# A change to a kernel

A Trainium2 kernel in raw Bass. Each change is traced through the code before it is run; then its result is given, and at the end why.

## The inputs

From the reference program:

~~~python
kernel_name = 'mk_gnn_preln_d4_gnn_r32_c6fd5d'
~~~

The reference program's inputs, by name, type and shape:

~~~text
x: float32 [3125, 64]
src: int32 [103125]
dst: int32 [103125]
edge_attr_64: float32 [103125, 64]
edge_attr_64_n2: float32 [103125, 64]
edge_type_8: int32 [103125]
edge_weight: float32 [103125]
L0_gnn_W_self: float32 [2, 64, 64]
L0_gnn_W_neigh: float32 [2, 64, 64]
L0_gnn_b_neigh: float32 [2, 64]
L1_gnn_a_mu0: float32 [64]
L1_gnn_a_ls0: float32 [64]
L1_gnn_a_mu1: float32 [64]
L1_gnn_a_ls1: float32 [64]
L1_gnn_W0: float32 [64, 64]
L1_gnn_b0: float32 [64]
L1_gnn_W1: float32 [64, 64]
L1_gnn_b1: float32 [64]
L2_gnn_W1l: float32 [64, 320]
L2_gnn_b1l: float32 [320]
L2_gnn_W1r: float32 [64, 320]
L2_gnn_b1r: float32 [320]
L2_gnn_att1: float32 [5, 64]
L2_gnn_bias1: float32 [64]
L2_gnn_W2l: float32 [64, 320]
L2_gnn_b2l: float32 [320]
L2_gnn_W2r: float32 [64, 320]
L2_gnn_b2r: float32 [320]
L2_gnn_att2: float32 [5, 64]
L2_gnn_bias2: float32 [64]
L2_gnn_Wfc: float32 [64, 64]
L2_gnn_bfc: float32 [64]
L3_gnn_W1: float32 [8, 64, 64]
L3_gnn_Q1: float32 [8, 64, 4]
L3_gnn_K1: float32 [8, 64, 4]
L3_gnn_b1: float32 [64]
L3_gnn_W2: float32 [8, 64, 64]
L3_gnn_Q2: float32 [8, 64, 4]
L3_gnn_K2: float32 [8, 64, 4]
L3_gnn_b2: float32 [64]
~~~

## The kernel

This version passes the check below. Parts that the changes do not touch are left out, as marked.

~~~python
import concourse.bass as bass
from concourse import mybir
from concourse.alu_op_type import AluOpType as ALU
from contextlib import ExitStack
F32 = mybir.dt.float32
BF16 = mybir.dt.bfloat16
I32 = mybir.dt.int32
ACT = mybir.ActivationFunctionType
AX = mybir.AxisListType.X
P = 128
N = 3125
E = 103125
D = 64
BN = 125
# ... lines 15 to 17 left out
NT = 7
NS = NT * P
EP = 125
HALF = 8
U = 2 * HALF
# ... lines 23 to 25 left out
BANK = 512
R = 8
HA = 5
HR = 4
# ... lines 30 to 33 left out
FAR = -1e30
SRC, SRC_TYPE, BLOCK, DLOC, WEIGHT, SRC_LO, SRC_HI, TYPE = range(8)
assert NCH * C >= E + NB * C and NCH % U == 0 and NS >= NCH
def build(nc, io, out):
    ctx = ExitStack()
    with ctx:
        phase = [0]
        def sb(name, shape, dt=F32, stack=ctx):
            return stack.enter_context(nc.sbuf_tensor(f"{name}_{phase[0]}", shape, dt))
# ... lines 43 to 60 left out
        pos = sb("pos", [P, P])
# ... lines 62 to 104 left out
        with st:
# ... lines 106 to 123 left out
            be = sb("be", [P, 2, NT], F32, st)
# ... lines 125 to 147 left out
            with nc.Block() as block:
# ... lines 149 to 215 left out
                def _(pe):
# ... lines 217 to 220 left out
                    for k in range(2):
                        last = nc.tensor.transpose(ps_row[0:NT, k * P:(k + 1) * P], be[:, k, :], ident[:, :])
                    last.then_inc(s_rowsT, 1)
                    pe.wait_ge(s_slotA, 1)
                    for a in range(NREC):
                        if a >= 2:
                            pe.wait_ge(s_slotC, a - 1)
                        for t in range(NT):
                            last = nc.tensor.transpose(ps_turn[:, a % 2, t * P:(t + 1) * P], fin[:, a, t, :], ident[:, :])
                        last.then_inc(s_slotT, 1)
                @block.scalar
                def _(act):
                    act.wait_ge(s_rowsT, 1)
                    nc.scalar.activation(rows7[:, :, :], ps_row[0:NT, 0:2 * P].rearrange("t (k c) -> t k c", k=2),
                                         ACT.Copy).then_inc(s_rowsC, 1)
                    for a in range(NREC):
# ... lines 237 to 240 left out
                        nc.scalar.activation(dest, ps_turn[:, a % 2, 0:NS].rearrange("p (g e) -> p g e", e=HALF), ACT.Copy).then_inc(s_slotC, 1)
                    act.wait_ge(s_x, 16 * 39)
                    for k in (1, 3):
                        last = nc.scalar.activation(e_ls[:, k, :], e_ls[:, k, :], ACT.Exp)
                    last.then_inc(s_slotC, 1)
# ... lines 246 to 329 left out
        def norm(act, dve, part_of, st_tiles):
# ... lines 331 to 339 left out
            link(v.tensor_tensor(cen[:, :, :], X[:, :, :], mean[:, :].unsqueeze(2).to_broadcast([BN, NB, D]), ALU.subtract))
# ... lines 341 to 345 left out
            link(v.tensor_tensor(cen[:, :, :], cen[:, :, :], var[:, :].unsqueeze(2).to_broadcast([BN, NB, D]), ALU.mult))
# ... lines 347 to 361 left out
        class Counted:
            def __init__(self, name, credit=0):
                self.sem, self.base, self.credit = sem(name), 0, credit
            def at(self, n):
                return self.base + self.credit + n
            def over(self, n):
                self.base += self.credit + n
        staged = [Counted(f"staged_{h}") for h in range(2)]
        gathered = [Counted(f"gathered_{j}") for j in range(U)]
# ... lines 371 to 379 stand in the diff
        z_made = Counted("z_made", 2)
        self_kept = Counted("self_scores_kept", 2)
        leaky_made = Counted("leaky_made")
        pool_seen = sem("pool_saw_stage")
        sp_seen = sem("sp_saw_stash")
        pe_seen = sem("pe_saw_stage")
# ... lines 386 to 393 left out
        def stage_half(sp, stage, i, h, others=()):
            sp.wait_ge(chunk_done.sem, chunk_done.at((i - 1) * U + HALF * (h + 1)))
# ... lines 396 to 401 left out
        def gather_loop(pool, stage, G, width, table, field):
            with pool.Fori(0, TURNS) as i:
                for h in range(2):
                    pool.wait_ge(staged[h].sem, staged[h].at(16 * i + 16))
                    pool.sem_inc(pool_seen, 1)
                    for j in range(HALF * h, HALF * (h + 1)):
                        pool.indirect_dma_start(G[:, j, 0:width], None, table,
                                                bass.IndirectOffsetOnAxis(stage[:, h, field, j % HALF:j % HALF + 1], 0)
# ... lines 410 to 416 stand in the diff
                nc.tensor.matmul(ps[:, k * BANK:(k + 1) * BANK], zero[:, 0:P], zero[:, :], start=True, stop=True)
        def sum_chunk(ps_sum, S, j, M, width, block):
            return nc.tensor.matmul(ps_sum[0:BN, bass.ds(block * P, width)], S[:, j, :], M,
                                    start=False, stop=True, skip_group_check=True)
        def sums(ps_sum, width):
            return ps_sum[0:BN, 0:NB * P].rearrange("p (b f) -> p b f", f=P)[:, :, 0:width]
        def once(name):
            return sem(f"{name}_{phase[0]}")
        dense_ready = Counted("dense_ready")
        turned_b = Counted("blocks_turned")
        copied_b = Counted("blocks_copied")
        multiplied_b = Counted("blocks_multiplied")
        taken_b = Counted("blocks_taken")
        def dense(cat, k, pieces, take, before=None, after=None, sp_program=None, between=None, act_between=None):
            phase[0] += 1
            es = ExitStack()
            with es:
# ... lines 434 to 436 left out
                with nc.Block() as block:
# ... lines 438 to 451 left out
                    def _(pe):
# ... lines 453 to 458 left out
                        for b in range(NB):
# ... lines 460 to 464 left out
                            for n, w in enumerate(pieces):
                                last = nc.tensor.matmul(ps_o[0:BN, b % 2, n, 0:w.shape[1]], catT[0:k, b % 2, 0:BN], w,
                                                        start=True, stop=True)
                            last.then_inc(multiplied_b.sem, 1)
                    @block.scalar
                    def _(act):
                        for b in range(NB):
# ... lines 472 to 474 left out
                            nc.scalar.activation(catT[0:k, b % 2, 0:BN], ps_t[0:k, b % 2, 0:BN], ACT.Copy).then_inc(copied_b.sem, 1)
# ... lines 476 to 496 left out
        def weighted_sums(SUM, hist):
            phase[0] += 1
            es = ExitStack()
            with es:
                stage = sb("stage", [P, 2, R, HALF], I32, es)
                stage_f = stage[:, :, :, :].bitcast(F32)
                G = sb("gathered_rows", [P, U, D], F32, es)
                M = sb("messages", [P, U, D + 1], F32, es)
                S = sb("onehots", [P, U, BN], F32, es)
# ... lines 506 to 509 left out
                ps_sum = pb("ps_sum", [P, 7 * BANK], F32, es)
# ... lines 511 to 513 left out
                with nc.Block() as block:
# ... lines 515 to 528 left out
                    def _(pool):
                        gather_loop(pool, stage, G, D, node_table, SRC)
                    @block.scalar
                    def _(act):
                        with act.Fori(0, TURNS) as i:
                            for h in range(2):
                                act.wait_ge(staged[h].sem, staged[h].at(16 * i + 16))
                                for j in range(HALF * h, HALF * (h + 1)):
                                    act.wait_ge(gathered[j].sem, gathered[j].at(16 * i + 16))
                                    nc.scalar.activation(M[:, j, 0:D], G[:, j, :], ACT.Copy,
                                                         scale=stage_f[:, h, WEIGHT, j % HALF:j % HALF + 1]).then_inc(msg_made.sem, 1)
                    @block.vector
                    def _(dve):
                        v = nc.vector
                        v.memset(zero[:, :], 0.0)
                        v.memset(M[:, :, D:D + 1], 1.0).then_inc(ready, 1)
                        with dve.Fori(0, TURNS) as i:
                            for h in range(2):
                                dve.wait_ge(staged[h].sem, staged[h].at(16 * i + 16))
                                if hist:
                                    for tile, field, w in ((Lo, SRC_LO, P), (Hi, SRC_HI, NB)):
                                        v.tensor_tensor(tile[:, HALF * h:HALF * (h + 1), :],
                                                        pos[:, 0:w].unsqueeze(1).to_broadcast([P, HALF, w]),
                                                        stage_f[:, h, field, :].unsqueeze(2).to_broadcast([P, HALF, w]), ALU.is_equal)
                                make_onehots(S, i, h).then_inc(onehot_made.sem, 1)
                        dve.wait_ge(finished, 1)
                        if hist:
                            v.tensor_copy(HIST[:, :], ps_hist[:, 0:NB]).then_inc(hist_made, 1)
                        link(v.tensor_copy(SUM[:, :, :], sums(ps_sum, D + 1)))
                        if hist:
# ... lines 559 to 565 stand in the diff
                        with pe.Fori(0, TURNS) as i:
                            for j in range(U):
                                h = j // HALF
                                if j % HALF == 0:
                                    pe.wait_ge(staged[h].sem, staged[h].at(16 * i + 16))
                                    pe.sem_inc(pe_seen, 1)
# ... lines 572 to 578 left out
                                pe.wait_ge(msg_made.sem, msg_made.at(i * U + j + 1))
                                sum_chunk(ps_sum, S, j, M[:, j, :], D + 1, at[j % 4]).then_inc(chunk_done.sem, 1)
# ... lines 581 to 584 left out
                msg_made.over(NCH)
                onehot_made.over(2 * TURNS)
                chunk_done.over(NCH)
        def attribute_sums(SUM, attr):
            phase[0] += 1
            es = ExitStack()
            with es:
                stage = sb("stage", [P, 2, R, HALF], I32, es)
                stage_f = stage[:, :, :, :].bitcast(F32)
                G = sb("gathered_rows", [P, U, 2 * D], F32, es)
                A = sb("attributes", [P, U, D], F32, es)
                S = sb("onehots", [P, U, BN], F32, es)
                zero = sb("zero_bank", [P, BANK], F32, es)
                ps_sum = pb("ps_sum", [P, 7 * BANK], F32, es)
                ready, finished = (once(x) for x in ("set_up", "loop_over"))
                with nc.Block() as block:
                    @block.sync
                    def _(sp):
                        with sp.Fori(0, TURNS) as i:
                            for h in range(2):
                                stage_half(sp, stage, i, h)
                                for q in range(0, HALF, 4):
                                    first = nc.values_load_multi_w_load_instructions(
                                        rows[0:1, 1, bass.ds(i * U + HALF * h + q, 4)], engines=[mybir.EngineType.SP],
# ... lines 609 to 613 left out
                    def _(pool):
                        gather_loop(pool, stage, G, D, node_table, SRC)
                    @block.vector
                    def _(dve):
                        v = nc.vector
                        v.memset(zero[:, :], 0.0).then_inc(ready, 1)
                        with dve.Fori(0, TURNS) as i:
                            for h in range(2):
                                dve.wait_ge(staged[h].sem, staged[h].at(16 * i + 16))
                                make_onehots(S, i, h).then_inc(onehot_made.sem, 1)
                                for j in range(HALF * h, HALF * (h + 1)):
                                    dve.wait_ge(gathered[j].sem, gathered[j].at(16 * i + 16))
                                    dve.wait_ge(attr_loaded[j].sem, attr_loaded[j].at(16 * i + 16))
                                    v.tensor_tensor(G[:, j, D:2 * D], G[:, j, 0:D], A[:, j, :], ALU.mult).then_inc(msg_made.sem, 1)
                        dve.wait_ge(finished, 1)
# ... lines 629 to 635 stand in the diff
                            for j in range(U):
                                h = j // HALF
                                if j % HALF == 0:
                                    pe.wait_ge(staged[h].sem, staged[h].at(16 * i + 16))
                                    pe.sem_inc(pe_seen, 1)
                                if j % 4 == 0:
# ... lines 642 to 644 left out
                                pe.wait_ge(msg_made.sem, msg_made.at(i * U + j + 1))
                                sum_chunk(ps_sum, S, j, G[:, j, :], 2 * D, at[j % 4]).then_inc(chunk_done.sem, 1)
                        nc.tensor.matmul(ps_sum[:, 6 * BANK + 3 * P:7 * BANK], zero[:, 0:P], zero[:, 0:P], start=False, stop=True,
# ... lines 648 to 650 left out
                msg_made.over(NCH)
                onehot_made.over(2 * TURNS)
                chunk_done.over(NCH)
# ... lines 654 to 745 left out
        PEN_L, PEN_R, CONT, LAST = range(4)
        ROW_L, ROW_R, ROW_C, LINK_L, LINK_R, LINK_C = range(6)
        def segments_phase():
            phase[0] += 1
            es = ExitStack()
            with es:
# ... lines 752 to 760 left out
                ends_made, ends_turned, links_made, links_turned, masks_made, masks_stored, products = (once(x) for x in (
                    "ends_made", "ends_turned", "links_made", "links_turned", "masks_made", "masks_stored", "weight_products"))
                with nc.Block() as block:
                    @block.vector
                    def _(dve):
                        v = nc.vector
                        link(v.tensor_copy(ends[:, 0, :, :], key[:, :, 0].unsqueeze(2).to_broadcast([P, NT, HA])))
                        v.tensor_copy(ends[:, 1, :, :], key[:, :, C - 1].unsqueeze(2).to_broadcast([P, NT, HA])).then_inc(ends_made, 1)
# ... lines 769 to 795 left out
                    def _(pe):
                        pe.wait_ge(ends_made, 1)
                        for k in range(2):
                            for t in range(NT):
                                last = nc.tensor.transpose(ps_r[0:HA, k, t * P:(t + 1) * P], ends[:, k, t, :], ident[:, :])
                        last.then_inc(ends_turned, 1)
                        for l in range(2):
                            for k in range(2):
                                for r in range(R):
                                    n = ((l * 2 + k) * R + r) * HR
                                    last = nc.tensor.matmul(ps_w[0:D, n:n + HR], w3t[:, l, r, :], kq[:, l, r, k, :], start=True, stop=True)
                        last.then_inc(products, 1)
                        pe.wait_ge(links_made, 1)
                        for t in range(NT):
                            last = nc.tensor.transpose(ps_c[:, t * HA:(t + 1) * HA], link_n[:, t * P:(t + 1) * P], ident[0:HA, 0:HA])
# ... lines 811 to 829 left out
        def softmax_phase(SCORE, heads, leaky, with_self):
            phase[0] += 1
            es = ExitStack()
            with es:
# ... lines 834 to 848 left out
                with nc.Block() as block:
# ... lines 850 to 855 left out
                    def _(pe):
                        for n in range(len(fields)):
                            if n >= 2:
                                pe.wait_ge(sm_copied_in.sem, sm_copied_in.at(n - 1))
                            for t in range(NT):
                                last = nc.tensor.transpose(ps_t[:, n % 2, t * P:(t + 1) * P], SCORE[:, t * P:(t + 1) * P, n], ident[:, :])
                            last.then_inc(sm_turned_in.sem, 1)
                        for n, (tile, at) in enumerate(rounds):
                            pe.wait_ge(sm_ends_made.sem, sm_ends_made.at(n + 1))
                            for t in range(NT):
                                last = nc.tensor.transpose(ps_r[0:heads, t * P:(t + 1) * P], by_chunk(tile)[:, :, t, at], ident[:, :])
                            last.then_inc(sm_ends_turned.sem, 1)
                            pe.wait_ge(sm_carry_made.sem, sm_carry_made.at(n + 1))
                            for t in range(NT):
                                last = nc.tensor.transpose(ps_c[:, t * heads:(t + 1) * heads], carry[:, t * P:(t + 1) * P],
# ... lines 871 to 873 left out
                        for n, (tile, h) in enumerate(fields):
                            if n >= 2:
                                pe.wait_ge(sm_copied_out.sem, sm_copied_out.at(n - 1))
                            for t in range(NT):
                                last = nc.tensor.transpose(ps_t[:, n % 2, t * P:(t + 1) * P], tile[:, h, t * P:(t + 1) * P], ident[:, :])
                            last.then_inc(sm_turned_out.sem, 1)
                    @block.scalar
                    def _(act):
                        for n, (tile, h) in enumerate(fields):
                            act.wait_ge(sm_turned_in.sem, sm_turned_in.at(n + 1))
                            nc.scalar.activation(tile[:, h, :], ps_t[:, n % 2, 0:NS], ACT.Copy).then_inc(sm_copied_in.sem, 1)
# ... lines 885 to 887 left out
                        for n in range(len(fields)):
                            act.wait_ge(sm_turned_out.sem, sm_turned_out.at(n + 1))
                            nc.scalar.activation(SCORE[:, :, n], ps_t[:, n % 2, 0:NS], ACT.Copy).then_inc(sm_copied_out.sem, 1)
                    @block.vector
                    def _(dve):
# ... lines 893 to 895 left out
                        def from_left(out_t, in_t, mask, op0, op1, start):
                            for h in range(heads):
                                last = v.tensor_tensor_scan(out_t[:, h, :], masks[:, mask, :], in_t[:, h, :], start, op0, op1)
                            link(last)
                        def from_right(out_t, in_t):
                            for h in range(heads):
                                last = v.tensor_tensor_scan(out_t[:, h, back], masks[:, PEN_R, back], in_t[:, h, back], FAR, ALU.add, ALU.max)
# ... lines 903 to 969 left out
        reduced = Counted("scores_reduced", 4)
        scored = Counted("scores_kept", 4)
        def turn_onehots(pe, S, ps_T, h, banks=(0, 1)):
            for k in banks:
                for q in range(4):
                    last = nc.tensor.transpose(ps_T[0:BN, k, q, :], S[:, HALF * h + 4 * k + q, :], ident_b[:, :])
                last.then_inc(turned.sem, 1)
        def copy_turned(act, ST, ps_T, i, h, k):
            act.wait_ge(turned.sem, turned.at(4 * i + 2 * h + k + 1))
            nc.scalar.activation(ST[0:BN, HALF * h + 4 * k:HALF * h + 4 * k + 4, :], ps_T[0:BN, k, 0:4, :], ACT.Copy).then_inc(turned_copied.sem, 1)
        def stash_half(act, G, width, stash, i, h):
            for j in range(HALF * h, HALF * (h + 1)):
                act.wait_ge(gathered[j].sem, gathered[j].at(16 * i + 16))
            act.dma_start(stash[bass.ds(2 * i + h, 1), :, :].rearrange("o p r -> (o p) r"),
                          G[:, HALF * h:HALF * (h + 1), 0:width].rearrange("p c f -> p (c f)")).then_inc(stashed[h].sem, 16)
        def pair_scores(SCORE, XR, l):
            phase[0] += 1
            FA = HA * D
            GW = FA + HA
            PW = FA + 2 * HA
            es = ExitStack()
            with es:
                stage = sb("stage", [P, 2, R, HALF], I32, es)
                G = sb("gathered_rows", [P, U, GW], F32, es)
                S = sb("onehots", [P, U, BN], BF16, es)
                ST = sb("onehots_turned", [P, U, P], BF16, es)
                Z = sb("z", [P, 4, 2, FA], F32, es)
                RED = sb("scores_half", [P, U, 3, HA], F32, es)
                ps_T = pb("ps_T", [P, 2, 8, P], BF16, es)
                ps_Z = pb("ps_Z", [P, 2, 2, BANK], F32, es)
                with nc.Block() as block:
                    @block.sync
                    def _(sp):
# ... lines 1003 to 1007 left out
                        with sp.Fori(0, TURNS) as i:
                            for h in range(2):
# ... lines 1010 to 1012 left out
                                sp.dma_start(stash_a[bass.ds(2 * i + h, 1), :, :].rearrange("o p r -> (o p) r"),
                                             G[:, HALF * h:HALF * (h + 1), :].rearrange("p c f -> p (c f)")).then_inc(stashed[h].sem, 16)
                                stage_next(i + 1, h)
                        for h in range(2):
                            sp.wait_ge(staged[h].sem, staged[h].at(16 * TURNS + 16))
                            sp.wait_ge(stashed[h].sem, stashed[h].at(16 * TURNS))
                    @block.gpsimd
                    def _(pool):
                        with pool.Fori(0, TURNS) as i:
                            for h in range(2):
                                pool.wait_ge(staged[h].sem, staged[h].at(16 * i + 16))
                                pool.sem_inc(pool_seen, 1)
                                pool.wait_ge(chunk_done.sem, chunk_done.at((i - 1) * U + HALF * (h + 1)))
                                pool.sem_inc(pool_seen, 1)
                                pool.wait_ge(stashed[h].sem, stashed[h].at(16 * i))
                                pool.sem_inc(pool_seen, 1)
                                for j in range(HALF * h, HALF * (h + 1)):
                                    pool.indirect_dma_start(G[:, j, :], None, xl_table,
                                                            bass.IndirectOffsetOnAxis(stage[:, h, SRC, j % HALF:j % HALF + 1], 0)
# ... lines 1032 to 1038 stand in the diff
                                pe.wait_ge(onehot_made.sem, onehot_made.at(2 * i + h + 1))
                            turn_onehots(pe, S, ps_T, h, (k,))
                        def turn(i, last_turn):
                            for h in range(2):
                                for q in range(HALF):
                                    j = HALF * h + q
                                    if q % 4 == 0:
                                        at = blocks_of(i * U + j)
                                    if q % 2 == 0:
                                        pair = 8 * i + j // 2
                                        pe.wait_ge(z_made.sem, z_made.at(pair - 1))
# ... lines 1050 to 1052 left out
                                    for k in range(3):
                                        last = nc.tensor.matmul(ps_Z[:, (j // 2) % 2, j % 2, 0:PW], ST[0:BN, j, :],
                                                                XR[:, k, bass.ds(at[q % 4] * PW, PW)], start=k == 0, stop=k == 2)
                                    if q % 2:
                                        last.then_inc(dest_made.sem, 1)
# ... lines 1058 to 1065 left out
                    def _(act):
                        def keep_self(i, p):
                            i, p = i + p // 8, p % 8
                            if p % 4 == 0:
                                act.wait_ge(scored.sem, scored.at(2 * (2 * i + p // 4 - 1)))
                            act.wait_ge(dest_made.sem, dest_made.at(8 * i + p + 1))
                            nc.scalar.activation(RED[:, 2 * p:2 * p + 2, 1:3, :], ps_Z[:, p % 2, :, FA:PW].rearrange("p c (k h) -> p c k h", h=HA),
                                                 ACT.Copy).then_inc(self_kept.sem, 1)
                        def turn(i, last_turn):
                            for p in range(8):
                                if not (last_turn and p == 7):
                                    keep_self(i, p + 1)
                                act.wait_ge(z_made.sem, z_made.at(8 * i + p + 1))
# ... lines 1079 to 1088 left out
                    def _(dve):
                        v = nc.vector
                        def onehots(i, h):
                            make_onehots(S, i, h).then_inc(onehot_made.sem, 1)
                        def add(i, p):
# ... lines 1094 to 1097 left out
                            dve.wait_ge(reduced.sem, reduced.at(8 * i + p - 3))
                            dve.wait_ge(self_kept.sem, self_kept.at(8 * i + p + 1))
                            v.tensor_tensor(Z[:, p % 4, :, :], G[:, j:j + 2, 0:FA], ps_Z[:, p % 2, :, 0:FA], ALU.add).then_inc(z_made.sem, 1)
                        def source_part(i, p):
                            i, h = i + p // 8, p % 8 // 4
                            half = slice(HALF * h, HALF * (h + 1))
                            dve.wait_ge(z_made.sem, z_made.at(8 * i + 4 * h + 4))
                            v.tensor_tensor(RED[:, half, 1, :], RED[:, half, 1, :], G[:, half, FA:GW], ALU.add).then_inc(chunk_done.sem, HALF)
                        def weigh(i, p):
                            i, p = i + p // 8, p % 8
                            dve.wait_ge(leaky_made.sem, leaky_made.at(8 * i + p + 1))
                            v.tensor_tensor(Z[:, p % 4, :, :], Z[:, p % 4, :, :],
                                            att_bc[:, l, :].unsqueeze(1).to_broadcast([P, 2, FA]), ALU.mult).then_inc(mult_made.sem, 1)
                        def reduce(i, p):
                            dve.wait_ge(scored.sem, scored.at(2 * (2 * i + p // 4 - 1)))
                            dve.wait_ge(mult_made.sem, mult_made.at(8 * i + p + 1))
                            v.tensor_reduce(RED[:, 2 * p:2 * p + 2, 0, :], Z[:, p % 4, :, :].rearrange("p c (h f) -> p c h f", f=D), AX, ALU.add).then_inc(reduced.sem, 1)
                        def score(i, h):
                            half = slice(HALF * h, HALF * (h + 1))
                            chunks = bass.ds(i * U + HALF * h, HALF)
                            dve.wait_ge(reduced.sem, reduced.at(8 * i + 4 * h + 4))
                            dve.wait_ge(chunk_done.sem, chunk_done.at(U * i + HALF * (h + 1)))
                            v.tensor_tensor(SCORE[:, chunks, 0:HA], RED[:, half, 0, :], RED[:, half, 1, :], ALU.add).then_inc(scored.sem, 1)
                            v.tensor_scalar(SCORE[:, chunks, HA:2 * HA], RED[:, half, 2, :], 1.0, None, ALU.mult).then_inc(scored.sem, 1)
# ... lines 1122 to 1145 left out
                for c in (*gathered, *stashed):
                    c.over(16 * TURNS)
                for c, n in ((onehot_made, 2 * TURNS), (chunk_done, NCH), (turned, 4 * TURNS), (turned_copied, 4 * TURNS), (dest_made, NCH // 2),
                             (z_made, NCH // 2), (self_kept, NCH // 2), (leaky_made, NCH // 2), (mult_made, NCH // 2), (reduced, NCH // 2),
                             (scored, 4 * TURNS)):
                    c.over(n)
        def relation_scores(SCORE, XQ):
            phase[0] += 1
            FR = D + HR
            es = ExitStack()
            with es:
                stage = sb("stage", [P, 2, R, HALF], I32, es)
                stage_f = stage[:, :, :, :].bitcast(F32)
                G = sb("gathered_rows", [P, U, FR], F32, es)
                S = sb("onehots", [P, U, BN], BF16, es)
                ST = sb("onehots_turned", [P, U, P], BF16, es)
# ... lines 1162 to 1166 left out
                with nc.Block() as block:
                    @block.sync
                    def _(sp):
                        with sp.Fori(0, TURNS) as i:
                            for h in range(2):
                                stage_half(sp, stage, i, h, (stashed[h],))
                        for c in stashed:
                            sp.wait_ge(c.sem, c.at(16 * TURNS))
                    @block.gpsimd
                    def _(pool):
# ... lines 1177 to 1183 stand in the diff
                                pe.wait_ge(staged[h].sem, staged[h].at(16 * i + 16))
                                pe.sem_inc(pe_seen, 1)
                                pe.wait_ge(onehot_made.sem, onehot_made.at(2 * i + h + 1))
                                turn_onehots(pe, S, ps_T, h)
                                for q in range(HALF):
# ... lines 1189 to 1193 left out
                                    for k in range(3):
                                        last = nc.tensor.matmul(ps_Q[:, h, q * R * HR:(q + 1) * R * HR], ST[0:BN, j, :],
                                                                XQ[:, k, bass.ds(at[q % 4] * (R * HR), R * HR)], start=k == 0, stop=k == 2)
                                last.then_inc(dest_made.sem, 1)
                    @block.scalar
                    def _(act):
                        with act.Fori(0, TURNS) as i:
                            for h in range(2):
                                copy_turned(act, ST, ps_T, i, h, 0)
                                copy_turned(act, ST, ps_T, i, h, 1)
                                stash_half(act, G, FR, stash_r, i, h)
                    @block.vector
                    def _(dve):
                        v = nc.vector
                        link(v.memset(SCORE[:, NCH:NS, :], 0.0))
                        with dve.Fori(0, TURNS) as i:
                            for h in range(2):
                                dve.wait_ge(staged[h].sem, staged[h].at(16 * i + 16))
                                make_onehots(S, i, h).then_inc(onehot_made.sem, 1)
                                v.tensor_tensor(T1[:, h, :, :], pos[:, 0:R].unsqueeze(1).to_broadcast([P, HALF, R]),
                                                stage_f[:, h, TYPE, :].unsqueeze(2).to_broadcast([P, HALF, R]), ALU.is_equal).then_inc(leaky_made.sem, 1)
                                dve.wait_ge(leaky_made.sem, leaky_made.at(2 * i + h + 1))
                                dve.wait_ge(dest_made.sem, dest_made.at(2 * i + h + 1))
                                v.tensor_tensor(PQ[:, h, :, :, :], ps_Q[:, h, 0:HALF * R * HR].rearrange("p (c r h) -> p c r h", r=R, h=HR),
                                                T1[:, h, :, :].unsqueeze(3).to_broadcast([P, HALF, R, HR]), ALU.mult).then_inc(mult_made.sem, 1)
                                dve.wait_ge(mult_made.sem, mult_made.at(2 * i + h + 1))
                                v.tensor_reduce(RED[:, h, :, :], PQ[:, h, :, :, :].rearrange("p c r h -> p c h r"), AX, ALU.add).then_inc(reduced.sem, 1)
                                for j in range(HALF * h, HALF * (h + 1)):
                                    dve.wait_ge(gathered[j].sem, gathered[j].at(16 * i + 16))
                                dve.wait_ge(reduced.sem, reduced.at(2 * i + h + 1))
                                v.tensor_tensor(SCORE[:, bass.ds(i * U + HALF * h, HALF), :], RED[:, h, :, :],
                                                G[:, HALF * h:HALF * (h + 1), D:FR], ALU.add).then_inc(chunk_done.sem, HALF)
                for c in (*staged, *gathered, *stashed):
                    c.over(16 * TURNS)
                for c, n in ((onehot_made, 2 * TURNS), (chunk_done, NCH), (turned, 4 * TURNS), (turned_copied, 4 * TURNS), (dest_made, 2 * TURNS),
                             (leaky_made, 2 * TURNS), (mult_made, 2 * TURNS), (reduced, 2 * TURNS)):
                    c.over(n)
        def shared_sums(SUM, SCORE, heads, width, stash, with_self):
            phase[0] += 1
            out_w = D + heads
            HT = 4
            LT = TURNS * 2 // HT
            arrived = (*loaded, *staged)
# ... lines 1237 to 1245 stand in the diff
                ps_sum = pb("ps_sum", [P, 7 * BANK], F32, es)
                ready, finished = (once(x) for x in ("set_up", "loop_over"))
                with nc.Block() as block:
                    @block.sync
                    def _(sp):
                        def load_rows(i, h):
                            sp.dma_start(G[:, HALF * h:HALF * (h + 1), :].rearrange("p c f -> p (c f)"),
                                         stash[bass.ds(HT * i + h, 1), :, :].rearrange("o p r -> (o p) r")).then_inc(arrived[h].sem, 16)
                        def turn(i):
                            for h in range(HT):
                                if with_self:
                                    sp.wait_ge(mult_made.sem, mult_made.at(HT * i + h + 1))
                                    sp.sem_inc(sp_seen, 1)
                                    sp.wait_ge(act_multiplied.sem, act_multiplied.at(2 * HALF * (HT * i + h + 1)))
                                else:
                                    sp.wait_ge(msg_made.sem, msg_made.at(HT * i + h + 1))
                                sp.sem_inc(sp_seen, 1)
                                load_rows(i + 1, h)
                        for h in range(HT):
                            load_rows(0, h)
                        with sp.Fori(0, LT - 1) as i:
                            turn(i)
                    @block.vector
                    def _(dve):
                        v = nc.vector
                        v.memset(zero[:, :], 0.0).then_inc(ready, 1)
# ... lines 1272 to 1285 stand in the diff
                                    dve.wait_ge(act_multiplied.sem, act_multiplied.at(2 * HALF * n))
                                    v.tensor_tensor(PR[:, h % 2, :, 0:2, :], PR[:, h % 2, :, 0:2, :], PR[:, h % 2, :, 2:4, :], ALU.add).then_inc(folded.sem, 1)
                                    dve.wait_ge(folded.sem, folded.at(n))
                                    v.tensor_tensor(M[:, half, 0:D], PR[:, h % 2, :, 0, :], PR[:, h % 2, :, 1, :], ALU.add).then_inc(msg_made.sem, 1)
# ... lines 1290 to 1296 stand in the diff
                    if with_self:
                        @block.scalar
# ... lines 1299 to 1321 stand in the diff
                                        pe.wait_ge(onehot_made.sem, onehot_made.at(HT * i + h + 1))
                                        pe.wait_ge(msg_made.sem, msg_made.at(HT * i + h + 1))
# ... lines 1324 to 1330 stand in the diff
                for c in arrived:
                    c.over(16 * LT)
                for c, n in ((onehot_made, 2 * TURNS), (msg_made, 2 * TURNS), (own_copied, 2 * TURNS), (chunk_done, NCH)):
                    c.over(n)
                if with_self:
                    for c in (mult_made, folded, shares_kept):
# ... lines 1337 to 1340 left out
        for l in range(2):
            FA = HA * D
            GW = FA + HA
            PW = FA + 2 * HA
            ls = ExitStack()
            with ls:
                phase[0] += 1
                SCORE = sb("score", [P, NS, 2 * HA], F32, ls)
                xs = ExitStack()
                with xs:
# ... lines 1351 to 1353 left out
                    with xt:
# ... lines 1355 to 1402 left out
                        def split(act, b):
                            def part(k, g, ready, made):
                                act.wait_ge(ready, g + 1)
                                nc.scalar.activation(parts(k, g), XRg[:, g % 2, :, :], ACT.Copy).then_inc(made, 1)
# ... lines 1407 to 1465 left out
        for l in range(2):
            FR = D + HR
            ls = ExitStack()
            with ls:
                phase[0] += 1
                SCORE = sb("score", [P, NS, HR], F32, ls)
# ... lines 1472 to 1547 left out
~~~

## The check

Each version is built for the chip and then run in the instruction-level simulator with its race detector on. The run must end, and the outputs must be finite and agree with the reference within bounds. A version can fail by a data race, a semaphore race, a deadlock, NaN or inf, wrong values, a read of memory that it has not written, or a refusal by the build. The simulator fills memory that was never written with NaN and refuses most reads of bytes that still belong to an earlier tile.

## Change 1, to the kernel above

~~~diff
--- before.py
+++ after.py
@@ -371,9 +371,9 @@
         stashed = [Counted(f"stashed_{h}", 16) for h in range(2)]
         loaded = [Counted(f"loaded_{h}") for h in range(2)]
         attr_loaded = [Counted(f"attr_loaded_{j}") for j in range(U)]
-        msg_made = Counted("messages_made")
+        msg_made = Counted("messages_made", 2)
         onehot_made = Counted("onehots_made")
-        chunk_done = Counted("chunks_done", U)
+        chunk_done = Counted("chunks_done", 2 * U)
         turned = Counted("onehots_turned")
         turned_copied = Counted("turned_copied")
         dest_made = Counted("dest_rows_made")
@@ -410,7 +410,7 @@
                                                 ).then_inc(gathered[j].sem, 16)
         def make_onehots(S, i, h, halves=2):
             return nc.vector.tensor_tensor(
-                S[:, HALF * (h % 2):HALF * (h % 2 + 1), :], pos[:, 0:BN].unsqueeze(1).to_broadcast([P, HALF, BN]),
+                S[:, HALF * h:HALF * (h + 1), :], pos[:, 0:BN].unsqueeze(1).to_broadcast([P, HALF, BN]),
                 dloc[:, bass.ds(i * halves * HALF + HALF * h, HALF)].unsqueeze(2).to_broadcast([P, HALF, BN]), ALU.is_equal)
         def zero_sums(ps, zero, banks):
             for k in range(banks):
@@ -559,7 +559,8 @@
                             link(v.tensor_copy(deg_in[:, :], SUM[:, :, D]))
                     @block.tensor
                     def _(pe):
-                        nc.tensor.nop().then_inc(chunk_done.sem, U)
+                        for c in (chunk_done, msg_made):
+                            nc.tensor.nop().then_inc(c.sem, c.credit)
                         pe.wait_ge(ready, 1)
                         zero_sums(ps_sum, zero, 7)
                         zero_sums(ps_hist, zero, 1)
@@ -629,7 +630,8 @@
                         link(v.tensor_copy(SUM[:, :, :], sums(ps_sum, 2 * D)))
                     @block.tensor
                     def _(pe):
-                        nc.tensor.nop().then_inc(chunk_done.sem, U)
+                        for c in (chunk_done, msg_made):
+                            nc.tensor.nop().then_inc(c.sem, c.credit)
                         pe.wait_ge(ready, 1)
                         zero_sums(ps_sum, zero, 7)
                         with pe.Fori(0, TURNS) as i:
@@ -1032,7 +1034,7 @@
                                                             ).then_inc(gathered[j].sem, 16)
                     @block.tensor
                     def _(pe):
-                        for c, n in ((chunk_done, U), (z_made, 2), (self_kept, 2), (reduced, 4), (scored, 4), (stashed[0], 16), (stashed[1], 16)):
+                        for c, n in ((chunk_done, 2 * U), (z_made, 2), (self_kept, 2), (reduced, 4), (scored, 4), (stashed[0], 16), (stashed[1], 16)):
                             nc.tensor.nop().then_inc(c.sem, n)
                         def turn_next(i, h, k):
                             if k == 0:
@@ -1177,7 +1179,7 @@
                         gather_loop(pool, stage, G, FR, rel_table, SRC_TYPE)
                     @block.tensor
                     def _(pe):
-                        for c, n in ((chunk_done, U), (reduced, 4), (stashed[0], 16), (stashed[1], 16)):
+                        for c, n in ((chunk_done, 2 * U), (reduced, 4), (stashed[0], 16), (stashed[1], 16)):
                             nc.tensor.nop().then_inc(c.sem, n)
                         with pe.Fori(0, TURNS) as i:
                             for h in range(2):
@@ -1237,9 +1239,10 @@
             es = ExitStack()
             with es:
                 G = sb("kept_rows", [P, HT * HALF, width], F32, es)
-                S = sb("onehots", [P, U, BN], F32, es)
-                M = sb("messages", [P, U, out_w], F32, es)
-                PR = sb("products", [P, 2, HALF, heads, D], F32, es) if with_self else None
+                S = sb("onehots", [P, HT * HALF, BN], F32, es)
+                M = sb("messages", [P, HT * HALF, out_w], F32, es)
+                PR = sb("products", [P, 2, HALF, heads - 1, D], F32, es) if with_self else None
+                PL = sb("products_last", [P, HT * HALF, D], F32, es) if with_self else None
                 SH = sb("shares_half", [P, 2, HALF, 2 * heads], F32, es) if with_self else None
                 DH = heads - 2
                 zero = sb("zero_bank", [P, BANK], F32, es)
@@ -1272,14 +1275,14 @@
                         with dve.Fori(0, LT) as i:
                             for h in range(HT):
                                 n = HT * i + h + 1
-                                mine = slice(HALF * h, HALF * (h + 1))
-                                half = slice(HALF * (h % 2), HALF * (h % 2 + 1))
+                                half = slice(HALF * h, HALF * (h + 1))
                                 share = SCORE[:, bass.ds(HALF * (HT * i + h), HALF), :]
-                                dve.wait_ge(chunk_done.sem, chunk_done.at(HALF * (HT * i + h - 1)))
+                                dve.wait_ge(chunk_done.sem, chunk_done.at(HALF * (HT * (i - 1) + h + 1)))
                                 make_onehots(S, i, h, HT).then_inc(onehot_made.sem, 1)
                                 dve.wait_ge(arrived[h].sem, arrived[h].at(16 * i + 16))
                                 if with_self:
-                                    v.tensor_tensor(PR[:, h % 2, :, 0:DH, :], G[:, mine, 0:DH * D].rearrange("p c (h f) -> p c h f", f=D),
+                                    dve.wait_ge(msg_made.sem, msg_made.at(n - 2))
+                                    v.tensor_tensor(PR[:, h % 2, :, 0:DH, :], G[:, half, 0:DH * D].rearrange("p c (h f) -> p c h f", f=D),
                                                     share[:, :, 0:DH].unsqueeze(3).to_broadcast([P, HALF, DH, D]), ALU.mult).then_inc(mult_made.sem, 1)
                                     v.tensor_scalar(M[:, half, D:out_w], share[:, :, heads:2 * heads], 1.0, None, ALU.mult).then_inc(own_copied.sem, 1)
                                     dve.wait_ge(mult_made.sem, mult_made.at(n))
@@ -1290,7 +1293,7 @@
                                 else:
                                     v.tensor_scalar(M[:, half, D:out_w], share, 1.0, None, ALU.mult).then_inc(own_copied.sem, 1)
                                     v.tensor_tensor(M[:, half, 0:D].rearrange("p c (h f) -> p c h f", h=heads),
-                                                    G[:, mine, 0:D].rearrange("p c (h f) -> p c h f", h=heads),
+                                                    G[:, half, 0:D].rearrange("p c (h f) -> p c h f", h=heads),
                                                     share.unsqueeze(3).to_broadcast([P, HALF, heads, D // heads]), ALU.mult).then_inc(msg_made.sem, 1)
                         dve.wait_ge(finished, 1)
                         link(v.tensor_copy(SUM[:, :, :], sums(ps_sum, out_w)))
@@ -1299,23 +1302,26 @@
                         def _(act):
                             with act.Fori(0, LT) as i:
                                 for h in range(HT):
-                                    act.wait_ge(chunk_done.sem, chunk_done.at(HALF * (HT * i + h - 1)))
+                                    act.wait_ge(msg_made.sem, msg_made.at(HT * i + h - 1))
+                                    act.wait_ge(chunk_done.sem, chunk_done.at(HALF * (HT * (i - 1) + h + 1)))
                                     nc.scalar.activation(SH[:, h % 2, :, :], SCORE[:, bass.ds(HALF * (HT * i + h), HALF), :], ACT.Copy).then_inc(shares_kept.sem, 1)
                                     act.wait_ge(shares_kept.sem, shares_kept.at(HT * i + h + 1))
                                     act.wait_ge(arrived[h].sem, arrived[h].at(16 * i + 16))
                                     for q in range(HALF):
                                         for k in range(DH, heads):
-                                            nc.scalar.activation(PR[:, h % 2, q, k, :], G[:, HALF * h + q, k * D:(k + 1) * D], ACT.Copy,
+                                            product = PR[:, h % 2, q, k, :] if k < heads - 1 else PL[:, HALF * h + q, :]
+                                            nc.scalar.activation(product, G[:, HALF * h + q, k * D:(k + 1) * D], ACT.Copy,
                                                                  scale=SH[:, h % 2, q, k:k + 1]).then_inc(act_multiplied.sem, 1)
                     @block.tensor
                     def _(pe):
-                        nc.tensor.nop().then_inc(chunk_done.sem, U)
+                        for c in (chunk_done, msg_made):
+                            nc.tensor.nop().then_inc(c.sem, c.credit)
                         pe.wait_ge(ready, 1)
                         zero_sums(ps_sum, zero, 7)
                         with pe.Fori(0, LT) as i:
                             for h in range(HT):
                                 for q in range(HALF):
-                                    j = HALF * (h % 2) + q
+                                    j = HALF * h + q
                                     if q % 4 == 0:
                                         at = blocks_of(HALF * (HT * i + h) + q)
                                     if q == 0:
@@ -1324,7 +1330,7 @@
                                         pe.wait_ge(own_copied.sem, own_copied.at(HT * i + h + 1))
                                     last = sum_chunk(ps_sum, S, j, M[:, j, :], out_w, at[q % 4])
                                     if with_self:
-                                        last = sum_chunk(ps_sum, S, j, PR[:, h % 2, q, heads - 1, :], D, at[q % 4])
+                                        last = sum_chunk(ps_sum, S, j, PL[:, j, :], D, at[q % 4])
                                     last.then_inc(chunk_done.sem, 1)
                         nc.tensor.matmul(ps_sum[:, 6 * BANK + 3 * P:7 * BANK], zero[:, 0:P], zero[:, 0:P], start=False, stop=True,
                                          skip_group_check=True).then_inc(finished, 1)
~~~

### Trace

1. Hunks in order.
 - Counters: `msg_made` gets credit 2, `chunk_done` credit 2U = 32.
 - `make_onehots`: the S slice uses h, not h % 2.
 - `weighted_sums`, `attribute_sums`: PE nops give `chunk_done` +32, then `msg_made` +2.
 - `pair_scores`, `relation_scores`: the `chunk_done` nop becomes 2U.
 - `shared_sums` tiles: S and M have 32 slots, PR loses one head, PL is new with 32 slots.
 - DVE in `shared_sums`: `half` is slot h, the `chunk_done` wait moves back, and a `msg_made` wait is added under `with_self`.
 - ACT: a new `msg_made` wait; the last head goes to PL.
 - PE: two nops, j = 8h + q, last head read from PL.

2. Do the credits and bases stay in step? `over` adds `self.credit + n`. The five printed phases that call `over` on `chunk_done` each issue a nop of 32. The three that call it on `msg_made` (`weighted_sums`, `attribute_sums`, `shared_sums`) each issue 2. The counts agree. `stage_half` at i = 0, h = 0 waits for base + 32 − 16 + 8 = base + 24, and at h = 1 for base + 32; the nop alone meets both. At i = 1, h = 0 it needs base + 40, so eight chunks are done. That is the same distance as before, since `at` carries the credit.

3. Onehots. `weighted_sums` and the score phases call with h in 0..1, so `h % 2` and h agree. `shared_sums` calls with h 0..3 into S of 32 slots: h = 3 gives 24:32, within bounds. The dloc index i·32 + 8h is unchanged.

4. Reuse of S and M in `shared_sums`. DVE waits `chunk_done.at(HALF * (HT * (i - 1) + h + 1))`. At i = 0 this is base + 8, 16, 24, 32, met by the credit. At i = 1, h = 0 it is base + 40, so PE has finished the eight chunks of slot 0. At the last trip i = LT − 1, h = 3, it is base + 32 + 8·4·(LT − 1), all chunks of the preceding trip. PE increments once per chunk on the last matmul that reads S, M and PL, so the slot is free at that count.

5. PR. With heads = 5, DH = 3 and PR has heads 0..3. DVE writes 0:3, ACT writes k = 3 to PR and k = 4 to PL. The fold `PR[..., 0:2, :] + PR[..., 2:4, :]` uses all four, and M takes the two halves, with PL added on PE. The sum has every head exactly once. Slot h % 2 is reused two halves later: DVE waits `msg_made.at(n - 2)`, ACT waits `at(HT*i+h-1)`, the same number. At n = 3 that is base + 3: credit 2 plus the first message, whose add read the slot last. At n = 1 it is base + 1, met only by the nop.

6. PL and SH. ACT writes PL slot h after the same `chunk_done` count as in step 4. PE reads PL after `msg_made`, whose producer on DVE waited `act_multiplied.at(2 * HALF * n)`, sixteen per half: both heads, PL included. SH slot h % 2 is rewritten after message n − 2, whose DVE chain includes that half's ACT products. These close.

7. G. SP reloads slot h after `mult_made` and all sixteen ACT products in the self path, and after `msg_made` in the other. The data accesses are covered in either case, if the semaphore counts are well defined.

8. Operands and space. PL is fp32 in SBUF, written by ACT and read as a moving operand of 64 columns; S is fp32 as before. Growth is S +8000, M +4416, PR −4096, PL +8192 = 16512 bytes per partition. The printed tiles of this phase come to about 94 KB, plus SCORE 35840. The persistent tiles are left out, so the total cannot be formed; `pair_scores` holds tiles of comparable size.

9. Who increments `msg_made`? It now has two sources: the PE nop (+2) and DVE or ACT (+1 each). Is the nop ordered before the first producer's increment? In the self path, yes: DVE must see base + 1 before its first increment, and only the nop can supply that.

10. The path without self. DVE does not wait on `msg_made`; that wait stands under `if with_self`. Its gates are `chunk_done` (base + 8 to base + 32 on the first trip, all met by the first nop) and `arrived`. The loop is `for c in (chunk_done, msg_made)`, so the `chunk_done` nop comes first and the `msg_made` nop after it. Nothing seen by DVE on the first trip follows the `msg_made` nop. DVE may therefore add one, two, three, four before +2 lands.

11. Which waits see that? SP waits `msg_made.at(HT * i + h + 1)`, base + 3 at i = 0, h = 0. It can be met by the nop and DVE's first message, or by DVE's first three messages with the nop still pending. Bytes are safe both ways, since message one is done. But the wait is met by different sets of increments, and here PE's nop and DVE's first three messages, two engines' increments to one semaphore, are unordered. The Trainium skill says the engines run in parallel and synchronise only through semaphores, so PE's second nop has no guaranteed time relative to DVE.

12. `weighted_sums` and `attribute_sums` have the same pattern: staging needs `chunk_done` only, so ACT or DVE can increment `msg_made` with no edge from the second nop. There the printed waiter is PE itself, which issues the nop before its wait, so the alternative set is less open. By contrast, `relation_scores` lists `stashed` after `reduced`, and staging waits on `stashed`, so its credits precede the producers' increments.

13. Deadlock: PE issues both nops before any wait, so every credit arrives. DVE's `at(n - 2)` is met by its own past increments and the credit. No cycle is seen.

14. Weighing. The dataflow, counts and slots close, including PL, the riskiest new buffer. The open place is the `msg_made` credit, unordered with the producers' increments where nobody waits for it first, with SP's base + 3 wait ambiguous. It does no harm to data, so a pass remains well possible if the detector judges only orders of accesses; a strict semaphore check should report it. The forecast is a semaphore race, held with moderate confidence.

Verdict before the run: it fails with a semaphore race (chance of passing: 47 in 100).

### Result

The version failed with a semaphore race.

~~~text
SemaphoreRace: DVE (I-12699) increments semaphore 159:messages_made from 3552 to 3553 and is not ordered after SP (I-12560)'s wait for it >= 3551, which can be met by PE (I-12735) (incremented it to 3550) and also by this update: on hardware the wait may pass after either.
~~~

## Trying a fix

Steps 10 and 11 found it. The base is 3548: PE's credit makes 3550, SP's first wait asks 3551, and DVE's third message is 3552 to 3553. The `msg_made` credit must precede `chunk_done`'s, which gates every producer; step 12's two phases share the slip.

~~~diff
--- before.py
+++ after.py
@@ -560,5 +560,5 @@
                     @block.tensor
                     def _(pe):
-                        for c in (chunk_done, msg_made):
+                        for c in (msg_made, chunk_done):
                             nc.tensor.nop().then_inc(c.sem, c.credit)
                         pe.wait_ge(ready, 1)
@@ -631,5 +631,5 @@
                     @block.tensor
                     def _(pe):
-                        for c in (chunk_done, msg_made):
+                        for c in (msg_made, chunk_done):
                             nc.tensor.nop().then_inc(c.sem, c.credit)
                         pe.wait_ge(ready, 1)
@@ -1315,5 +1315,5 @@
                     @block.tensor
                     def _(pe):
-                        for c in (chunk_done, msg_made):
+                        for c in (msg_made, chunk_done):
                             nc.tensor.nop().then_inc(c.sem, c.credit)
                         pe.wait_ge(ready, 1)
~~~

DVE's first wait, `chunk_done` at base + 8, can now pass only after both nops, so every message follows the credit that SP's wait counts. In the other two phases `stage_half` carries the same order through `staged`. No count, tile or wait changes, and both nops still precede every PE wait, so no deadlock is added. What remains is a second fault later in the path without self, wrong values, or the detector not ordering the two nops. Chance of passing: 88 in 100.

The patched version passed the check.

The run confirms that the reordered nops pass, though not on a chip. The patch cures the reported race and keeps the whole change. "must precede" is too strong: a DVE wait on `msg_made` without `with_self` would order the messages too. "gates every producer" guesses at left-out staging lines in `stage_half` and `weighted_sums`. No run tested the first two hunks alone, and neither phase was reported; they are not proven needed.

## Why change 1 failed

The rule that decides the case: for a wait for at least a count, an increment that it did not count is safe when ordered after the wait or after the increments that it counted. DVE's third message, the reported one, was ordered after neither SP's first wait nor the second nop.

Before the change `msg_made` had no credit, so PE never incremented it. In the self path, `dve.wait_ge(msg_made.sem, msg_made.at(n - 2))` supplies the order.

Only the checker objects: any count of base + 3 includes at least one finished message, so SP never reloads slot 0 early. That follows from the code; no chip run shows it (not run).

The trace in hindsight. The forecast was right. Steps 9 to 11 decided it, and they hold: the second nop has no edge to DVE's messages without self, and SP's first wait can be met by "the nop and DVE's first message, or by DVE's first three messages with the nop still pending".

The recounts hold: 24, 32 and 40 in step 2, 16512 bytes in step 8, base + 3 and base + 1 in step 5.

The result settles the doubt in step 14 whether the detector judges semaphores as well as accesses. Step 12 rested partly on left-out staging lines, and step 8's total could not be formed. Step 8's last clause is false: the tiles that `pair_scores` makes come to 40608 bytes per partition, less than half of the 94 KB beside which it sets them. The patched version passed, so the check found no second fault.

To carry over. When a semaphore gains a start credit from another engine, check on every path that each increment which a wait does not count is ordered after that wait, or after the increments that it counts, the credit among them; where the producers are released by a second credit, the order of the two nops can decide it.
